# Reordering the DVE and PE work inside each pass of the attention stage: score path earlier, accumulator adds later, expand ahead of sums

A Trainium2 kernel in raw Bass, reviewed for correctness before it was run.

## The reference

~~~python
import numpy as np
import jax
import jax.numpy as jnp
def _softmax(x, axis=-1):
    return jax.nn.softmax(x, axis=axis)
def _gelu(x):
    return jax.nn.gelu(x, approximate=True)
def _silu(x):
    return jax.nn.silu(x)
def _sigmoid(x):
    return jax.nn.sigmoid(x)
def _layernorm(x, axis=-1, eps=1e-05):
    m = jnp.mean(x, axis=axis, keepdims=True)
    v = jnp.var(x, axis=axis, keepdims=True)
    return (x - m) / jnp.sqrt(v + eps)
def _scatter_add(tgt, idx, src, axis=0):
    return tgt.at[idx].add(src)
def _segment_sum(src, seg, n):
    return jax.ops.segment_sum(src, seg, n)
kernel_name = 'mk_gnn_preln_d2_gnn_r8_8c6726'
def setup_inputs(seed: int=0):
    np.random.seed(seed)
    _w = jnp.asarray
    def _rec_inputs():
        import jax
        import jax.numpy as jnp
        _gk = jax.random.key(seed)
        x = -0.0008691 + 1 * jax.random.normal(jax.random.fold_in(_gk, 1), (6250, 128), jnp.float32)
        _s = jax.random.randint(jax.random.fold_in(_gk, 2), (50000,), 0, 6250, jnp.int32)
        _d = jax.random.randint(jax.random.fold_in(_gk, 3), (50000,), 0, 6250, jnp.int32)
        _loop = jnp.arange(6250, dtype=jnp.int32)
        src = jnp.concatenate([_s, _d, _loop])
        dst = jnp.concatenate([_d, _s, _loop])
        _o = jnp.argsort(dst, stable=True)
        src = src[_o]
        dst = dst[_o]
        return (x, src, dst)
    x, src, dst = _rec_inputs()
    def _L0_gnn_setup():
        import jax, jax.numpy as jnp
        import numpy as np
        N_NODES = 1250
        N_EDGES = 80000
        IN_DIM = 128
        OUT_DIM = 128
        key = jax.random.key(seed)
        k1, k2, k3 = jax.random.split(key, 3)
        x = jax.random.normal(k1, (N_NODES, IN_DIM), dtype=jnp.float32)
        edge_index = jax.random.randint(k2, (2, N_EDGES), 0, N_NODES, dtype=jnp.int64)
        W = jax.random.normal(k3, (IN_DIM, OUT_DIM), dtype=jnp.float32) * (1.0 / np.sqrt(IN_DIM))
        b = jnp.zeros((OUT_DIM,), dtype=jnp.float32)
        return {'x': x, 'edge_index': edge_index, 'W': W, 'b': b}
    _L0_gnn_all = _L0_gnn_setup()
    _L0_gnn_in = {k: v for k, v in _L0_gnn_all.items() if k in ('W', 'b')}
    del _L0_gnn_all
    def _L1_gnn_setup():
        import jax, jax.numpy as jnp
        import numpy as np
        D_MODEL = 128
        N_HEADS = 8
        HEAD_DIM = D_MODEL // N_HEADS
        N_NODES = 6250
        N_EDGES = 80000
        key = jax.random.key(seed)
        ks = jax.random.split(key, 10)
        sd = 1.0 / np.sqrt(D_MODEL)
        return {'node_embeds': jax.random.normal(ks[0], (N_NODES, D_MODEL), dtype=jnp.float32), 'edge_index': jax.random.randint(ks[1], (2, N_EDGES), 0, N_NODES, dtype=jnp.int64), 'Wq': jax.random.uniform(ks[2], (D_MODEL, D_MODEL), jnp.float32, -sd, sd), 'bq': jax.random.uniform(ks[3], (D_MODEL,), jnp.float32, -sd, sd), 'Wk': jax.random.uniform(ks[4], (D_MODEL, D_MODEL), jnp.float32, -sd, sd), 'bk': jax.random.uniform(ks[5], (D_MODEL,), jnp.float32, -sd, sd), 'Wv': jax.random.uniform(ks[6], (D_MODEL, D_MODEL), jnp.float32, -sd, sd), 'bv': jax.random.uniform(ks[7], (D_MODEL,), jnp.float32, -sd, sd), 'gamma': jnp.ones((D_MODEL,), jnp.float32), 'beta': jnp.zeros((D_MODEL,), jnp.float32)}
    _L1_gnn_all = _L1_gnn_setup()
    _L1_gnn_in = {k: v for k, v in _L1_gnn_all.items() if k in ('Wq', 'bq', 'Wk', 'bk', 'Wv', 'bv', 'gamma', 'beta')}
    del _L1_gnn_all
    return {'x': x, 'src': src, 'dst': dst, 'L0_gnn_W': _L0_gnn_in['W'], 'L0_gnn_b': _L0_gnn_in['b'], 'L1_gnn_Wq': _L1_gnn_in['Wq'], 'L1_gnn_bq': _L1_gnn_in['bq'], 'L1_gnn_Wk': _L1_gnn_in['Wk'], 'L1_gnn_bk': _L1_gnn_in['bk'], 'L1_gnn_Wv': _L1_gnn_in['Wv'], 'L1_gnn_bv': _L1_gnn_in['bv'], 'L1_gnn_gamma': _L1_gnn_in['gamma'], 'L1_gnn_beta': _L1_gnn_in['beta']}
def reference(x, src, dst, L0_gnn_W, L0_gnn_b, L1_gnn_Wq, L1_gnn_bq, L1_gnn_Wk, L1_gnn_bk, L1_gnn_Wv, L1_gnn_bv, L1_gnn_gamma, L1_gnn_beta):
    import jax
    import jax.numpy as jnp
    def _L0_gnn_ref(x, edge_index, W, b):
        import jax, jax.numpy as jnp
        import numpy as np
        N_NODES = 1250
        N_EDGES = 80000
        IN_DIM = 128
        OUT_DIM = 128
        n = x.shape[0]
        loop = jnp.arange(n, dtype=edge_index.dtype)
        src = jnp.concatenate([edge_index[0], loop])
        dst = jnp.concatenate([edge_index[1], loop])
        xw = x @ W
        ones = jnp.ones(dst.shape, dtype=x.dtype)
        deg = jax.ops.segment_sum(ones, dst, num_segments=n)
        dinv = jnp.where(deg > 0, jax.lax.rsqrt(deg), 0.0)
        norm = dinv[src] * dinv[dst]
        msg = xw[src] * norm[:, None]
        out = jax.ops.segment_sum(msg, dst, num_segments=n) + b
        return jax.nn.relu(out)
    def _L1_gnn_ref(node_embeds, edge_index, Wq, bq, Wk, bk, Wv, bv, gamma, beta):
        import jax, jax.numpy as jnp
        import numpy as np
        D_MODEL = 128
        N_HEADS = 8
        HEAD_DIM = D_MODEL // N_HEADS
        N_NODES = 6250
        N_EDGES = 80000
        num_nodes = node_embeds.shape[0]
        rows, cols = (edge_index[0], edge_index[1])
        src = node_embeds[rows]
        tgt = node_embeds[cols]
        q = (src @ Wq.T + bq).reshape(-1, N_HEADS, HEAD_DIM)
        k = (tgt @ Wk.T + bk).reshape(-1, N_HEADS, HEAD_DIM)
        v = (tgt @ Wv.T + bv).reshape(-1, N_HEADS, HEAD_DIM)
        att = jnp.einsum('ehd,ehd->eh', q, k) / jnp.sqrt(jnp.float32(HEAD_DIM))
        exp_att = jnp.exp(jnp.clip(att, -10.0, 10.0))
        att_sum = jax.ops.segment_sum(exp_att, rows, num_segments=num_nodes)
        att_norm = exp_att / (att_sum[rows] + 1e-08)
        weighted_v = (att_norm[..., None] * v).reshape(-1, D_MODEL)
        out = jax.ops.segment_sum(weighted_v, rows, num_segments=num_nodes)
        out = out + node_embeds
        mu = jnp.mean(out, axis=-1, keepdims=True)
        var = jnp.mean(jnp.square(out - mu), axis=-1, keepdims=True)
        out = (out - mu) * jax.lax.rsqrt(var + 1e-06) * gamma + beta
        return out
    edge_index = jnp.stack([src, dst])
    h = jnp.maximum(_layernorm(x, axis=-1), 0.0)
    x = x + _L0_gnn_ref(h, edge_index, L0_gnn_W, L0_gnn_b)
    h = jnp.maximum(_layernorm(x, axis=-1), 0.0)
    x = x + _L1_gnn_ref(h, edge_index, L1_gnn_Wq, L1_gnn_bq, L1_gnn_Wk, L1_gnn_bk, L1_gnn_Wv, L1_gnn_bv, L1_gnn_gamma, L1_gnn_beta)
    return x
_drawn_inputs = setup_inputs
def setup_inputs(seed=0):
    import zlib
    import numpy as np
    out = dict(_drawn_inputs(seed))
    spreads = {'L0_gnn_b': (0.0, 0.1), 'L1_gnn_gamma': (1.0, 0.2), 'L1_gnn_beta': (0.0, 0.1)}
    factors = {'L1_gnn_Wq': 5.994, 'L1_gnn_bq': 8.0, 'L1_gnn_Wk': 5.966, 'L1_gnn_bk': 8.0}
    for name, (base, spread) in spreads.items():
        noise = np.random.default_rng([zlib.crc32(name.encode()), seed]).standard_normal(out[name].shape)
        drawn = base * np.exp(spread * noise) if base else spread * noise
        out[name] = jnp.asarray(drawn.astype(out[name].dtype))
    for name, factor in factors.items():
        out[name] = (out[name] * factor).astype(out[name].dtype)
    return out
~~~

## The kernel before

This version passed the check below.

Parts that the change does not touch are left out, as marked.

~~~python
import concourse.bass as bass
from concourse import mybir
from contextlib import ExitStack
F32, F16, BF16 = mybir.dt.float32, mybir.dt.float16, mybir.dt.bfloat16
I32, U16 = mybir.dt.int32, mybir.dt.uint16
ALU = mybir.AluOpType
ACT = mybir.ActivationFunctionType
AX = mybir.AxisListType
ds = bass.ds
P = 128
D = 128
HEADS, HD = 8, 16
NODES, EDGES = 6250, 106250
NB = -(-NODES // P)
QUAD = 4
NODE_QUADS = -(-NB // QUAD)
LAST_QUAD = NB - (NODE_QUADS - 1) * QUAD
HALF_QUADS = NODE_QUADS // 2
NT = NODE_QUADS * QUAD
SPAN = 8
GROUPS = 4
BODY = SPAN * GROUPS
BODIES = -(-EDGES // (P * BODY))
ET = BODIES * BODY
EG = BODIES * GROUPS
LAST_TILE, LAST_FILL = EDGES // P, EDGES % P
HALF, HALVES = P // 2, 2 * NB
BATCH, SLOTS = 16, 2
ROUNDS = ET // (BATCH * SLOTS)
EARLY = 21
Y_ENDS = [6, 17, 32, NT]
Y_PARTS = len(Y_ENDS)
RANK_BODIES, RANKS = 5, 2 * -(-NB // 10)
RANK_START = 5
SORT_BODIES = BODIES - RANK_BODIES
SORTS = -(-ET // (SORT_BODIES * GROUPS))
V2S = SORTS - 1
SORT_T = SORTS * GROUPS * SORT_BODIES
PART_BODIES = [SORT_BODIES - SORT_BODIES // 2, SORT_BODIES // 2]
LAST_SORTS = [max(1, min(SORTS, LAST_TILE + 1 - (SORT_T - (GROUPS - k) * SORTS))) for k in range(GROUPS)]
CUT = PART_BODIES[0] * GROUPS * SORTS
PARTS, TILES = [slice(0, CUT), slice(CUT, SORT_T)], [CUT, SORT_T - CUT]
WIDTH = [-(-n // 8) * 8 for n in (NB + CUT, NB + (LAST_TILE + 1 - CUT) + NB)]
QUADS = 4
GROUP = QUAD * QUADS
FETCHED = GROUP - QUAD
PASSES = -(-sum(WIDTH) // FETCHED)
ST = -(-(PASSES + 1) * FETCHED // P) * P
FT = -(-(PASSES + 1) * QUAD // P) * P
WINDOWS = 3
META = 8
ROW = 2 * P + META
MSG = D + HEADS
NOWHERE = 131072.0
LIN = 16
MID = 255
EPS_H, EPS_OUT, EPS_SUM = 1e-5, 1e-6, 1e-8
def build(nc, x_in, src_in, dst_in, src_by_lane_in, dst_by_lane_in, dst_rows_in, w0_in, b0_in, wqkv_in, bqkv_in, gamma_in, beta_in,
          y_tab, kv_tab, tile_tab, out):
    ctx = ExitStack()
    def sb(name, shape, dt=F32):
        return ctx.enter_context(nc.sbuf_tensor(name, shape, dt))
    def sem(name):
        return ctx.enter_context(nc.semaphore(name))
# ... lines 65 to 73 left out
    with ctx:
# ... lines 75 to 121 left out
        with ExitStack() as c1, nc.Block() as block:
            def sb1(name, shape, dt=F32):
                return c1.enter_context(nc.sbuf_tensor(name, shape, dt))
            def ps1(name, shape):
                return c1.enter_context(nc.psum_tensor(name, shape, F32))
# ... lines 127 to 210 left out
            bucket_hot, off_ready = sem("bucket_hot"), sem("off_ready")
            y_part = lambda n: slice(Y_ENDS[n - 1] if n > 0 else 0, Y_ENDS[n])
            @block.sync
            def _(sp):
# ... lines 215 to 260 left out
            def _(v):
# ... lines 262 to 411 left out
                def edges(i, beside):
                    lows, highs, mores = tables(i)
                    for k in range(GROUPS):
# ... lines 415 to 418 left out
                        with v.If(hi > lo):
# ... lines 420 to 428 left out
                            more_hots(i, k, hi, more)
                        v.wait_ge(sum_done[(k - 2) % GROUPS], i + (1 if k < 2 else 2))
                        v.wait_ge(rel_set, i * GROUPS + k + 1)
                        one_hots(hot[:, k % 2, :, :], rel[:, k, :]).then_inc(hot_ready[k], 1)
                        beside(k, 0)
                        v.wait_ge(hot_ready[k], i + 2)
                        v.wait_ge(acc_done[(k - 2) % GROUPS], i + 1)
                        v.wait_ge(sum_done[before], i + (1 if k == 0 else 2))
                        add_first(lows[k], before)
                        if k < GROUPS - 1:
                            relative(i, k + 1, lows[k + 2])
                        else:
                            relative(i + 1, 0, lows[k + 2])
                        beside(k, 1)
# ... lines 443 to 493 left out
                for part in range(2):
                    def sort_body(n, sorts):
                        def move(k, half):
                            if k == 0 and half == 0:
# ... lines 498 to 502 left out
                                v.wait_ge(cols_staged, n * 2 + 2)
                            v.wait_ge(moved[(k - 2) % GROUPS], n + (1 if k < 2 else 2))
                            last = None
                            for m in (range(sorts[k] // 2), range(sorts[k] // 2, sorts[k]))[half]:
# ... lines 507 to 568 left out
            def _(act):
# ... lines 570 to 623 left out
                def values(n, sorts):
                    act.wait_ge(cols_staged, n * 2 + 2)
                    for k in range(GROUPS):
                        act.wait_ge(v1_ready[(k - 2) % GROUPS], n + (1 if k < 2 else 2))
                        for m in range(sorts[k]):
                            last = nc.scalar.activation(sort_t[:, k % 2, m, :], iota_h[:, 0:P], ACT.Abs,
                                                        bias=minus[:, LO, k * SORTS + m:k * SORTS + m + 1])
                        last.then_inc(t_ready, 1)
                        act.wait_ge(t_ready, n * GROUPS + k + 1)
                        act.wait_ge(moved[(k - 2) % GROUPS], n + (1 if k < 2 else 2))
                        for m in range(sorts[k]):
                            c = k * SORTS + m
                            for to, v in ((sort_v1, V1),) if m < V2S else ((sort_v1, V1), (sort_v2, V2)):
                                last = nc.scalar.activation(to[:, k % 2, m, :], sort_t[:, k % 2, m, :], ACT.Relu,
                                                            bias=staged[:, v, c:c + 1], scale=minus[:, v, c:c + 1])
# ... lines 639 to 730 left out
        with ExitStack() as c3, nc.Block() as block:
            def sb3(name, shape, dt=F32):
                return c3.enter_context(nc.sbuf_tensor(name, shape, dt))
            def ps3(name, shape):
                return c3.enter_context(nc.psum_tensor(name, shape, F32))
# ... lines 736 to 741 left out
            TG = ST // P
# ... lines 743 to 746 left out
            LOW, HIGH, TIDX, NARROW, RANK, BEFORE, MOVE, FILL = range(8)
# ... lines 748 to 769 left out
            BIAS_ROWS = 2 * 32 + 1
            REST_PAIR = (HALF_QUADS - 1) // 2
# ... lines 772 to 805 left out
            def _(act):
# ... lines 807 to 835 left out
                def passes_in_order():
                    by_pass = lambda tab, per_pass: tab[:, 0:(PASSES + 1) * per_pass].rearrange("p (i k) -> p i k", k=per_pass)
                    here, ahead = slice(0, PASSES + 1), slice(1, PASSES + 2)
                    act.wait_ge(tables_in, 16 * 3)
                    for to, of in ((pass_tab[:, ahead, 0:QUAD], by_pass(fetched_tab, FETCHED)[:, :, 2 * QUAD:FETCHED]),
                                   (pass_tab[:, ahead, QUAD:2 * QUAD], by_pass(filled_tab, QUAD)),
                                   (pass_tab[:, here, 2 * QUAD:GROUP], by_pass(fetched_tab, FETCHED)[:, :, 0:2 * QUAD]),
                                   (pass_tab[:, ahead, GROUP:GROUP + 1], by_pass(low_tab, QUAD)[:, :, QUAD - 1:QUAD]),
                                   (pass_tab[:, here, GROUP + 1:GROUP + QUAD], by_pass(low_tab, QUAD)[:, :, 0:QUAD - 1])):
                        nc.scalar.activation(to, of, ACT.Copy)
# ... lines 846 to 1028 left out
        with ExitStack() as c4, nc.Block() as block:
            def sb4(name, shape, dt=F32):
                return c4.enter_context(nc.sbuf_tensor(name, shape, dt))
            def ps4(name, shape):
                return c4.enter_context(nc.psum_tensor(name, shape, F32))
# ... lines 1034 to 1036 left out
            hot = flat_x[:, GROUP * 2 * D:GROUP * 3 * D].rearrange("p (u k d) -> p u k d", u=QUADS, k=QUAD)
            hotT, prod = (by_tile[:, n * 2 * QUAD * P:(n + 1) * 2 * QUAD * P].rearrange("p (s k d) -> p s k d", s=2, k=QUAD) for n in range(2))
            from_low = weights[:, 0:QUAD * P]
            from_src = [weights[:, QUAD * P:2 * QUAD * P], flat_x[:, GROUP * 3 * D:GROUP * 3 * D + QUAD * P]]
            minus_lane = sb4("minus_lane", [P, 1])
            lanes = sb4("window_lanes", [P, WINDOWS])
            hot_low = sb4("hot_low", [P, WINDOWS, QUAD * P])
            att = sb4("att", [P, 2, QUAD * HEADS])
            attc = sb4("attc", [P, 2, QUAD * HEADS])
            msg = sb4("msg", [P, QUADS, QUAD, MSG])
            ps_off = ps4("ps_off", [P, QUAD * P])
            ps_kv = ps4("ps_kv", [P, 2, 2 * D])
            ps_q = [ps4(f"ps_q{k}", [P, QUAD, D]) for k in range(2)]
            ps_m = [[ps4(f"ps_m{k}{g}", [P, 2, 256]) for g in range(2)] for k in range(2)]
            per_quad = lambda name, quads=QUADS: [sem(f"kv_{name}{u}") for u in range(quads)]
            idx_set, rows_in, hot_ready, hotT_ready, q_ready = (
                per_quad("idx_set", QUADS - 1), per_quad("rows_in", QUADS - 1), per_quad("hot_ready"), per_quad("hotT_ready"),
                per_quad("q_ready"))
            src_in, off_made, lane_set = [sem(f"kv_src_in{n}") for n in range(2)], sem("kv_off_made"), sem("kv_lane_set")
            prod_done, clip_done, w_ready, msg_ready, sum_done, acc_done = (
                per_quad("prod_done"), per_quad("clip_done"), per_quad("w_ready"), per_quad("msg_ready"),
                per_quad("sum_done"), per_quad("acc_done"))
            att_done = sem("att_done")
            tile_added = sem("tile_added")
            low_in, hot_low_ready, fill_done, filled = (
                sem("low_in"), sem("hot_low_ready"), sem("fill_done"), sem("filled"))
            def of_pass(engine, i, part):
                return loads(engine, pass_tab[0:1, ds(i, 1), part].rearrange("p i k -> p (i k)"), NB - 1)
            def columns(i, u):
                return ds(i * FETCHED + u * QUAD, QUAD) if u < QUADS - 1 else ds(ST + i * QUAD, QUAD)
            def passes_of(engine):
                return loads(engine, passes_tab[0:1, 0:1], PASSES, 1)[0]
            def load_low(engine, i):
                rows_of_quad = tile_tab[ds(ST + i * QUAD, QUAD), P:2 * P]
                engine.dma_start(from_low.rearrange("p (k d) -> p k d", k=QUAD),
                                 rows_of_quad.unsqueeze(0).to_broadcast([P, QUAD, P])).then_inc(low_in, 16)
            @block.sync
            def _(sp):
                def load_src(i, u, after=sp.wait_ge):
                    after(off_made, i * QUADS + u + 1)
                    first = i * FETCHED + u * QUAD if u < QUADS - 1 else ST + i * QUAD
                    sp.dma_start(from_src[u % 2].rearrange("p (k d) -> p k d", k=QUAD),
                                 tile_tab[ds(first, QUAD), 0:P].unsqueeze(0).to_broadcast([P, QUAD, P])).then_inc(src_in[u % 2], 16)
                passes = passes_of(mybir.EngineType.SP)
                with sp.Fori(0, passes) as i:
                    for u in range(QUADS):
                        load_src(i, u)
                for u in range(QUADS - 1):
                    load_src(passes, u, lambda semaphore, value: wait_positive(sp, semaphore, value))
            @block.gpsimd
            def _(pool):
                with pool.Fori(0, passes_of(mybir.EngineType.Pool)) as i:
                    for u in range(QUADS - 1):
                        pool.wait_ge(msg_ready[u], i + 1)
                        pool.wait_ge(idx_set[u], i + 1)
                        pool.nop(nofuse=True)
                        for k in range(QUAD):
                            pool.indirect_dma_start(
                                out=rows[:, u, k, :], out_offset=None, in_=kv_tab,
                                in_offset=bass.IndirectOffsetOnAxis(ap=idx[:, u, k:k + 1], axis=0),
                            ).then_inc(rows_in[u], 16)
            @block.vector
            def _(v):
                for u in range(QUADS):
                    v.sem_inc(msg_ready[u], 1)
                    v.sem_inc(prod_done[u], 1)
                    v.sem_inc(acc_done[u], 1)
                def one_hot(i, u):
                    nc.vector.tensor_tensor(hot[:, u, :, :],
                                            iota[:, 1:P + 1].unsqueeze(1).to_broadcast([P, QUAD, P]),
                                            src_t[:, columns(i, u)].unsqueeze(2).to_broadcast([P, QUAD, P]),
                                            ALU.is_equal).then_inc(hot_ready[u], 1)
                def hots_of_low(i):
                    v.wait_ge(low_in, (i + 1) * 16)
                    v.wait_ge(fill_done, i * QUAD)
                    for w in range(WINDOWS):
                        last = nc.vector.tensor_scalar(hot_low[:, w, :], from_low, lanes[:, w:w + 1], None, ALU.is_equal)
                    last.then_inc(hot_low_ready, 1)
                def products(i, u):
                    if u < QUADS - 1:
                        v.wait_ge(rows_in[u], (i + 1) * (16 * QUAD))
                    else:
                        v.wait_ge(filled, (i + 1) * 2)
                    v.wait_ge(q_ready[u], i + 1)
                    nc.vector.tensor_tensor(prod[:, u % 2, :, :], ps_q[u % 2][:, :, :], rows[:, u, :, 0:D],
                                            ALU.mult).then_inc(prod_done[u], 1)
                def scores(i, u):
                    v.wait_ge(prod_done[u], i + 2)
                    nc.vector.tensor_reduce(att[:, u % 2, :], prod[:, u % 2, :, :].rearrange("p t (h c) -> p (t h) c", c=HD),
                                            AX.X, ALU.add).then_inc(att_done, 1)
                def clip(i, u):
                    v.wait_ge(att_done, i * QUADS + u + 1)
                    nc.vector.tensor_scalar(attc[:, u % 2, :], att[:, u % 2, :], -40.0, 40.0, ALU.max, ALU.min)\
                        .then_inc(clip_done[u], 1)
                def values(i, u):
                    v.wait_ge(w_ready[u], i + 1)
                    nc.vector.tensor_tensor(
                        msg[:, u, :, 0:D].rearrange("p t (h c) -> p t h c", c=HD),
                        rows[:, u, :, D:2 * D].rearrange("p t (h c) -> p t h c", c=HD),
                        msg[:, u, :, D:MSG].unsqueeze(3).to_broadcast([P, QUAD, HEADS, HD]),
                        ALU.mult).then_inc(msg_ready[u], 1)
                def add_sums(i, u, k, b):
                    if k == 0:
                        v.wait_ge(sum_done[u], i + 1)
                    if k > 0:
                        v.wait_ge(tile_added, i * (QUADS * (QUAD - 1)) + u * (QUAD - 1) + k)
                    elif u > 0:
                        v.wait_ge(acc_done[u - 1], i + 2)
                    else:
                        v.wait_ge(acc_done[QUADS - 1], i + 1)
                    nc.vector.tensor_tensor(acc[:, ds(b, 1), :], acc[:, ds(b, 1), :],
                                            ps_m[u % 2][k // 2][:, k % 2:k % 2 + 1, 0:MSG],
                                            ALU.add).then_inc(tile_added if k < QUAD - 1 else acc_done[u], 1)
                def run_pass(i, begun):
                    buckets = of_pass(mybir.EngineType.DVE, i, slice(0 if begun else 2 * QUAD, GROUP))
                    for u in range(QUADS):
                        def tile_sums(k):
                            if u >= 2:
                                add_sums(i, u - 2, k, buckets[(u if begun else u - 2) * QUAD + k])
                            elif begun:
                                add_sums(i - 1, u + 2, k, buckets[u * QUAD + k])
                        if u > 0:
                            values(i, u - 1)
                        elif begun:
                            values(i - 1, QUADS - 1)
                        tile_sums(0)
                        products(i, u)
                        tile_sums(1)
                        if u == 2:
                            hots_of_low(i + 1)
                        scores(i, u)
                        tile_sums(2)
                        clip(i, u)
                        one_hot(i if u < 2 else i + 1, (u + 2) % QUADS)
                        tile_sums(3)
                nc.vector.tensor_scalar(minus_lane[:, :], lane[:, :], -1.0, -1.0, ALU.mult, ALU.add).then_inc(lane_set, 1)
                then(nc.vector.tensor_scalar(lanes[:, :], iota[:, 0:WINDOWS], float(P), lane[:, :], ALU.mult, ALU.add))
                v.wait_ge(low_in, 16)
                for w in range(WINDOWS):
                    last = nc.vector.tensor_scalar(hot_low[:, w, :], from_low, lanes[:, w:w + 1], None, ALU.is_equal)
                last.then_inc(hot_low_ready, 1)
                one_hot(0, 0)
                one_hot(0, 1)
                run_pass(0, False)
                with v.If(passes_of(mybir.EngineType.DVE) > 1):
                    passes = passes_of(mybir.EngineType.DVE)
                    with v.Fori(1, passes) as i:
                        run_pass(i, True)
                last_pass = v.alloc_register()
                v.reg_alu(last_pass, loads(mybir.EngineType.DVE, passes_tab[0:1, 1:2], PASSES - 1)[0], 0, ALU.max)
                end = v.snap(last_pass, min_val=0, max_val=PASSES - 1)
                buckets = of_pass(mybir.EngineType.DVE, end + 1, slice(0, 2 * QUAD))
                values(end, QUADS - 1)
                for k in range(QUAD):
                    add_sums(end, 2, k, buckets[k])
                one_hot(end + 1, 2)
                for k in range(QUAD):
                    add_sums(end, 3, k, buckets[QUAD + k])
                v.wait_ge(low_in, (end + 3) * 16)
                v.nop(nofuse=True)
            @block.scalar
            def _(act):
                act.sem_inc(off_made, 2)
                def set_idx(i, u):
                    nc.scalar.activation(idx[:, u, :], dst_t[:, columns(i, u)], ACT.Copy).then_inc(idx_set[u], 1)
                def copy_filled(i, half):
                    act.wait_ge(fill_done, i * QUAD + half * 2 + 2)
                    act.wait_ge(msg_ready[QUADS - 1], i + 1)
                    nc.scalar.activation(rows[:, QUADS - 1, half * 2:half * 2 + 2, :], ps_kv[:, :, :], ACT.Copy).then_inc(filled, 1)
                def distance(i, u):
                    act.wait_ge(src_in[u % 2], i * (16 * QUADS // 2) + 16 * (u // 2 + 1))
                    if u > 0:
                        act.wait_ge(hotT_ready[u - 1], i + 1)
                    elif not (isinstance(i, int) and i == 0):
                        act.wait_ge(hotT_ready[QUADS - 1], i)
                    nc.scalar.activation(ps_off[:, :], from_src[u % 2], ACT.Abs, bias=minus_lane[:, :]).then_inc(off_made, 1)
                def hot_of_src(i, u):
                    act.wait_ge(off_made, i * QUADS + u + 3)
                    if u >= 2:
                        act.wait_ge(q_ready[u - 2], i + 1)
                    elif not (isinstance(i, int) and i == 0):
                        act.wait_ge(q_ready[u + 2], i)
                    nc.scalar.activation(hotT[:, u % 2, :, :], ps_off[:, :].rearrange("p (k d) -> p k d", k=QUAD), ACT.Relu,
                                         bias=1.0, scale=-1.0).then_inc(hotT_ready[u], 1)
                load_low(act, 0)
                for u in range(QUADS - 1):
                    set_idx(0, u)
                nc.scalar.activation(warm[:, :], ones[:, 0:1], ACT.Exp)
                act.wait_ge(hot_low_ready, 1)
                load_low(act, 1)
                act.wait_ge(lane_set, 1)
                for u in range(2):
                    distance(0, u)
                    hot_of_src(0, u)
                distance(0, 2)
                copy_filled(0, 0)
                with act.Fori(0, passes_of(mybir.EngineType.Activation)) as i:
                    for u in range(QUADS):
                        hot_of_src(i if u < 2 else i + 1, (u + 2) % QUADS)
                        if u == 2:
                            copy_filled(i, 1)
                        act.wait_ge(clip_done[u], i + 1)
                        act.wait_ge(acc_done[u], i + 1)
                        nc.scalar.activation(msg[:, u, :, D:MSG], attc[:, u % 2, :].rearrange("p (t h) -> p t h", h=HEADS),
                                             ACT.Exp, scale=0.25).then_inc(w_ready[u], 1)
                        distance(i if u < 1 else i + 1, (u + 3) % QUADS)
                        if u < QUADS - 1:
                            set_idx(i + 1, u)
                        else:
                            act.wait_ge(hot_low_ready, i + 2)
                            load_low(act, i + 2)
                    copy_filled(i + 1, 0)
            @block.tensor
            def _(pe):
                def expand(i, u, buckets):
                    pe.wait_ge(hotT_ready[u], i + 1)
                    pe.wait_ge(prod_done[(u - 2) % QUADS], i + 2 if u >= 2 else i + 1)
                    for k in range(QUAD):
                        last = nc.tensor.matmul(ps_q[u % 2][:, k, :], hotT[:, u % 2, k, :], q[:, ds(buckets[k], 1), :],
                                                start=True, stop=True)
                    last.then_inc(q_ready[u], 1)
                def sums(i, u):
                    pe.wait_ge(hot_ready[u], i + 1)
                    pe.wait_ge(msg_ready[u], i + 2)
                    pe.wait_ge(acc_done[(u - 2) % QUADS], i + 2 if u >= 2 else i + 1)
                    for k in range(QUAD):
                        last = nc.tensor.matmul(ps_m[u % 2][k // 2][:, k % 2, 0:MSG], hot[:, u, k, :], msg[:, u, k, :],
                                                start=True, stop=True)
                    last.then_inc(sum_done[u], 1)
                def fill(i, k, low):
                    low = nc.s_assert_within(low, 0, NB - WINDOWS,
                                             skip_runtime_bounds_check_because="the chip takes the minimum of it and of this bound")
                    if k == 0:
                        pe.wait_ge(hot_low_ready, i + 1)
                    if k % 2 == 0 and not (isinstance(i, int) and i == 0 and k == 0):
                        pe.wait_ge(filled, i * 2 + k // 2)
                    for w in range(WINDOWS):
                        last = nc.tensor.matmul(ps_kv[:, k % 2, :], hot_low[:, w, k * P:(k + 1) * P], kv_s[:, ds(low + w, 1), :],
                                                start=w == 0, stop=w == WINDOWS - 1)
                    last.then_inc(fill_done, 1)
                begun = of_pass(mybir.EngineType.PE, 0, slice(2 * QUAD, GROUP + QUAD))
                expand(0, 0, begun[0:QUAD])
                expand(0, 1, begun[QUAD:2 * QUAD])
                for k in range(QUAD - 1):
                    fill(0, k, begun[2 * QUAD + 1 + k])
                with pe.Fori(0, passes_of(mybir.EngineType.PE)) as i:
                    ahead = of_pass(mybir.EngineType.PE, i + 1, slice(0, GROUP + QUAD))
                    for u in range(QUADS):
                        sums(i, u)
                        fill(i if u < 1 else i + 1, (u + 3) % QUADS, ahead[GROUP + u])
                        expand(i if u < 2 else i + 1, (u + 2) % QUADS, ahead[u * QUAD:(u + 1) * QUAD])
        with ExitStack() as c5, nc.Block() as block:
            den = c5.enter_context(nc.sbuf_tensor("den", [P, NT, HEADS], F32))
            scaled, summed, agg, first_normed, normed, weighed, stored = (
                sem("scaled"), sem("summed"), sem("agg4"),
                sem("first_normed"), sem("normed"), sem("weighed"), sem("stored"))
            norms_before = 3
            half, rest = slice(0, HALF_QUADS * QUAD), slice(HALF_QUADS * QUAD, NT)
            assert NODE_QUADS % 2 == 1 and HALF_QUADS % 2 == 0
            @block.vector
            def _(v):
                then(nc.vector.tensor_scalar(den[:, :, :], acc[:, :, D:MSG], EPS_SUM, None, ALU.add))
                then(nc.vector.reciprocal(den[:, :, :], den[:, :, :]))
                def divide(n, tiles):
                    part = ds(n * QUAD, tiles)
                    by_head = acc[:, part, 0:D].rearrange("p j (h c) -> p j h c", c=HD)
                    nc.vector.tensor_tensor(by_head, by_head, den[:, part, :].unsqueeze(3).to_broadcast([P, tiles, HEADS, HD]),
                                            ALU.mult).then_inc(scaled, 1)
                def statistics(n, tiles):
                    v.wait_ge(summed, n + 1)
                    part = ds(n * QUAD, tiles)
                    for k in range(tiles):
                        nc.vector.bn_stats(stats[:, part, :][:, k:k + 1, :], h[:, part, :][:, k:k + 1, :]).then_inc(agg, 1)
                def divide_ahead(i):
                    for n in (i * 2, i * 2 + 1):
                        divide(n + 2, QUAD)
                        statistics(n, QUAD)
                def normalise(n, part):
                    v.wait_ge(std_done, norms_before + n + 1)
                    then(nc.vector.reciprocal(rstd[:, part], rstd[:, part]))
                    nc.vector.scalar_tensor_tensor(out=nbias[:, part], in0=mean[:, part], scalar=-1.0, in1=rstd[:, part],
                                                   op0=ALU.mult, op1=ALU.mult).then_inc(norm_ready, 1)
                divide(0, QUAD)
                divide(1, QUAD)
                with v.Fori(0, HALF_QUADS // 2 + 1) as i:
                    divide_ahead(i)
                normalise(0, half)
                with v.Fori(HALF_QUADS // 2 + 1, (NODE_QUADS - 3) // 2) as i:
                    divide_ahead(i)
                divide(NODE_QUADS - 1, LAST_QUAD)
                statistics(NODE_QUADS - 3, QUAD)
                statistics(NODE_QUADS - 2, QUAD)
                statistics(NODE_QUADS - 1, LAST_QUAD)
                def normal(n):
                    j = n * QUAD
                    nc.vector.tensor_scalar(h[:, ds(j, 1), :], h[:, ds(j, 1), :], rstd[:, ds(j, 1)], nbias[:, ds(j, 1)],
                                            ALU.mult, ALU.add).then_inc(first_normed, 1)
                def weigh(n, tiles, first):
                    if first:
                        v.wait_ge(first_normed, n + (1 - HALF_QUADS))
                    if not first or tiles > 1:
                        v.wait_ge(normed, n + 1)
                    part = ds(n * QUAD, tiles)
                    nc.vector.tensor_tensor(h[:, part, :], h[:, part, :], gamma[:, :].unsqueeze(1).to_broadcast([P, tiles, D]),
                                            ALU.mult).then_inc(weighed, 1)
                def two_quads(i, tiles, first_odd, first_even, ahead):
                    weigh(i * 2 + 1, QUAD, first_odd)
                    if ahead:
                        normal(i * 2 + 3)
                        normal(i * 2 + 4)
                    weigh(i * 2 + 2, tiles, first_even)
                weigh(0, QUAD, False)
                last_pair = NODE_QUADS // 2 - 1
                for i in range(HALF_QUADS // 2 - 1):
                    if i == HALF_QUADS // 2 - 2:
                        normalise(1, rest)
                        v.wait_ge(norm_ready, norms_before + 2)
                        normal(HALF_QUADS)
                    two_quads(i, QUAD, False, False, False)
                two_quads(HALF_QUADS // 2 - 1, QUAD, False, True, True)
                with v.Fori(HALF_QUADS // 2, last_pair) as i:
                    two_quads(i, QUAD, True, True, True)
                two_quads(last_pair, LAST_QUAD, True, True, False)
            @block.gpsimd
            def _(pool):
                def add_input(n, tiles):
                    pool.wait_ge(scaled, n + 1)
                    part = ds(n * QUAD, tiles)
                    nc.gpsimd.tensor_tensor(h[:, part, :], h[:, part, :], acc[:, part, 0:D], ALU.add).then_inc(summed, 1)
                with pool.Fori(0, HALF_QUADS + 2) as n:
                    add_input(n, QUAD)
                pool.wait_ge(agg, HALF_QUADS * QUAD)
                moments(nc.gpsimd, pool_then, EPS_OUT, half).then_inc(var_ready, 1)
                with pool.Fori(HALF_QUADS + 2, NODE_QUADS - 1) as n:
                    add_input(n, QUAD)
                add_input(NODE_QUADS - 1, LAST_QUAD)
                pool.wait_ge(agg, NB)
                moments(nc.gpsimd, pool_then, EPS_OUT, rest).then_inc(var_ready, 1)
                def add_to_out(n, tiles):
                    pool.wait_ge(weighed, n + 1)
                    part = ds(n * QUAD, tiles)
                    nc.gpsimd.dma_start(out[:, part, :], h[:, part, :], accum_op=ALU.add).then_inc(stored, 16)
                with pool.Fori(0, NODE_QUADS - 1) as n:
                    add_to_out(n, QUAD)
                add_to_out(NODE_QUADS - 1, LAST_QUAD)
                pool.wait_ge(stored, 16 * NODE_QUADS)
            @block.scalar
            def _(act):
                nc.scalar.activation(warm[:, :], ones[:, 0:1], ACT.Sqrt)
                def deviation(n, part):
                    act.wait_ge(var_ready, norms_before + n + 1)
                    nc.scalar.activation(rstd[:, part], rstd[:, part], ACT.Sqrt).then_inc(std_done, 1)
                    act.wait_ge(norm_ready, norms_before + n + 1)
                def normal(n, tiles):
                    part = ds(n * QUAD, QUAD)
                    for k in tiles:
                        one = slice(k, k + 1)
                        last = nc.scalar.activation(h[:, part, :][:, one, :], h[:, part, :][:, one, :], ACT.Identity,
                                                    bias=nbias[:, part][:, one], scale=rstd[:, part][:, one])
                    last.then_inc(normed, 1)
                deviation(0, half)
                with act.Fori(0, HALF_QUADS) as n:
                    normal(n, range(QUAD))
                deviation(1, rest)
                with act.Fori(HALF_QUADS, NODE_QUADS - 1) as n:
                    normal(n, range(1, QUAD))
                if LAST_QUAD > 1:
                    normal(NODE_QUADS - 1, range(1, LAST_QUAD))
def kernel(**inputs):
    import numpy as np
    import concourse.bacc as bacc
    from concourse.bass_utils import run_bass_kernel_spmd as run
    def lanes(a, count):
        a = np.concatenate([a, np.repeat(a[-1:], count * P - len(a), axis=0)])
        return np.ascontiguousarray(np.swapaxes(a.reshape(count, P, *a.shape[1:]), 0, 1))
    def by_lane(a, pad):
# ... lines 1413 to 1432 left out
    args = {n: nc.dram_tensor(n, a.shape, mybir.dt.from_np(a.dtype), kind="ExternalInput").ap() for n, a in arrays.items()}
    args["y_tab"] = nc.dram_tensor("y_tab", (NB * P, D), F32, kind="Internal").ap()
    args["tile_tab"] = nc.dram_tensor("tile_tab", (ST + FT, ROW), F32, kind="Internal").ap()
    args["kv_tab"] = nc.dram_tensor("kv_tab", (NB * P, 2 * D), F32, kind="Internal").ap()
    args["out"] = nc.dram_tensor("out", (P, NB, D), F32, kind="ExternalOutput").ap()
# ... lines 1438 to 1441 left out
~~~

## The change

Each pass of the attention stage runs four quads through a pipeline: expand q by source, multiply with k, reduce to scores, clip, exponentiate, weigh v, and sum into the accumulator. The change leaves fewer accumulator adds between `products` and `clip` on the vector engine. It issues `products`, `one_hot` and `scores` first and moves most accumulator adds behind `clip`. On the tensor engine, `expand` for the quad two steps ahead now goes before `sums`, so the next `products` need not wait for the current quad's sums and fill.

~~~diff
--- before.py
+++ after.py
@@ -1158,18 +1158,17 @@
                         if u > 0:
                             values(i, u - 1)
                         elif begun:
                             values(i - 1, QUADS - 1)
-                        tile_sums(0)
                         products(i, u)
-                        tile_sums(1)
+                        one_hot(i if u < 2 else i + 1, (u + 2) % QUADS)
+                        scores(i, u)
                         if u == 2:
                             hots_of_low(i + 1)
-                        scores(i, u)
-                        tile_sums(2)
+                        tile_sums(0)
                         clip(i, u)
-                        one_hot(i if u < 2 else i + 1, (u + 2) % QUADS)
-                        tile_sums(3)
+                        for k in range(1, QUAD):
+                            tile_sums(k)
                 nc.vector.tensor_scalar(minus_lane[:, :], lane[:, :], -1.0, -1.0, ALU.mult, ALU.add).then_inc(lane_set, 1)
                 then(nc.vector.tensor_scalar(lanes[:, :], iota[:, 0:WINDOWS], float(P), lane[:, :], ALU.mult, ALU.add))
                 v.wait_ge(low_in, 16)
                 for w in range(WINDOWS):
@@ -1281,11 +1280,11 @@
                     fill(0, k, begun[2 * QUAD + 1 + k])
                 with pe.Fori(0, passes_of(mybir.EngineType.PE)) as i:
                     ahead = of_pass(mybir.EngineType.PE, i + 1, slice(0, GROUP + QUAD))
                     for u in range(QUADS):
+                        expand(i if u < 2 else i + 1, (u + 2) % QUADS, ahead[u * QUAD:(u + 1) * QUAD])
                         sums(i, u)
                         fill(i if u < 1 else i + 1, (u + 3) % QUADS, ahead[GROUP + u])
-                        expand(i if u < 2 else i + 1, (u + 2) % QUADS, ahead[u * QUAD:(u + 1) * QUAD])
         with ExitStack() as c5, nc.Block() as block:
             den = c5.enter_context(nc.sbuf_tensor("den", [P, NT, HEADS], F32))
             scaled, summed, agg, first_normed, normed, weighed, stored = (
                 sem("scaled"), sem("summed"), sem("agg4"),
~~~

## The check

The check is the build for the chip, then a run in the instruction-level simulator with its race detector on. The run must end, and the outputs must be finite and agree with the reference within bounds. The ways it can end:

A. it passes
B. a data race: two accesses to the same memory (SBUF, PSUM or DRAM) that nothing orders, a PSUM bank conflict among them
C. a semaphore race: a wait that different increments can meet, or an increment or clear that is not ordered with a wait and can change what the wait sees
D. deadlock or hang: instructions wait on each other for ever, whether the build finds the cycle, the simulator stops, or the run times out
E. NaN or inf turns up in an output or on the way
F. wrong values: finite, but they differ from the reference by more than the check allows
G. a read of memory that was never written or still holds another tile's data, or an access out of bounds
H. the build refuses the kernel: no space, an operand or instruction that the hardware rules do not allow, or a check of the builder such as low-precision accumulation
I. the chip stops the program with an error

## The review, before the run

**Riskiest: reuse of `hot[:, u]`.** There is one `hot` slot per quad. DVE writes it in `one_hot` and PE reads it in `sums` (`hot[:, u, k, :]`). RAW is covered by `pe.wait_ge(hot_ready[u], i + 1)`. `one_hot` contains no wait for the WAR side, so that order must come from waits DVE has already made.

At step u, `one_hot(i if u < 2 else i + 1, (u + 2) % QUADS)` overwrites the slot of quad (u-2)%4. That is the same quad whose sums `tile_sums(0)` collects, and `add_sums` with k == 0 holds `v.wait_ge(sum_done[u], i + 1)`. In the old order `tile_sums(0)` preceded `one_hot`, so the read was known to be finished. In the new order `one_hot` precedes `tile_sums(0)`.

A second guard could be `products(i, u)`, which waits on `q_ready[u]`. In the old PE order, `expand(i, 2)` followed `sums(i, 0)`, so `q_ready[2] >= i+1` implied that `sums(i, 0)` was done. The new PE order in trip i is `expand(i,2)`, `sums(i,0)`, `fill(i,3)`. `q_ready[2]` now says nothing about `sums(i,0)`. Either move alone would be safe; together they remove both guards.

Trace pass 0, u = 2, where `one_hot(1, 0)` writes `hot[:, 0]`:
- `values(0,1)` waits `w_ready[1] >= 1`. ACT gave that after `clip_done[1]` and the preset `acc_done[1]`; its earlier waits involve only `fill(0,0)`, `fill(0,1)` and expands.
- `products(0,2)` waits `rows_in[2] >= 64` and `q_ready[2] >= 1`. PE posts the latter before `sums(0,0)`.
- `hots_of_low(1)` waits `fill_done >= 4`, and `fill(0,3)` does follow `sums(0,0)`. It now stands after `one_hot`.
- No `tile_sums` has run before this point in pass 0.

So nothing orders PE's read in `sums(0,0)` before DVE's write.

The other steps are the same:
- u=0 writes slot 2 against `sums(i-1,2)`; `expand(i,0)` precedes it.
- u=1 writes slot 3 against `sums(i-1,3)`; `expand(i,1)` precedes it, and `copy_filled(i,0)` reaches only `fill(i,1)`.
- u=3 writes slot 1 against `sums(i,1)`; `filled` reaches only `fill(i,3)`, which comes before it.

In time, PE may usually finish first, so values could still be right. A race detector that follows semaphores does not depend on that.

**Deadlock.** `expand(i,2)` needs `hotT_ready[2]` and `prod_done[0] >= i+2`; both come from step 0 work that does not need `sums(i,0)`. `fill(i+1,0)` needs `hot_low_ready >= i+2` from DVE step 2, which needs `q_ready[2]` and `fill(i,3)`, both earlier on PE. `clip` now sits behind only `tile_sums(0)`, whose `sum_done` comes from an earlier PE step. No cycle found.

**Checked and safe:**
- `ps_q`: `expand` still waits `prod_done[(u - 2) % QUADS]`, so a bank is never rewritten while `products` reads it.
- `ps_m`: `sums` waits `acc_done[(u - 2) % QUADS]`; the parities use different banks.
- `acc`: the `tile_added` and `acc_done` chain is unchanged, k still runs 0 to 3, and the counts per pass are the same.
- `prod`, `att`, `attc`: DVE order plus `att_done` and `w_ready` cover reuse two quads later.
- `hotT`: ACT waits `q_ready` of the quad two back.
- `hot_low`, `ps_kv`: the `fill_done`, `filled` and `hot_low_ready` counts are unchanged.
- `msg`: the Exp write waits `acc_done[u] >= i+1`, which follows the old `sums`.
- `hot_ready`: only DVE increments it, in order, so `>= i+1` cannot be met by a wrong source.
- The tail's `one_hot(end + 1, 2)` follows `add_sums(end, 2, 0, …)`, so it is ordered.
- Shapes, dtypes, space and arithmetic do not change.

**Least trusted:** the moved `one_hot` together with the moved `expand`.

Chances: A 6%, B 86%, C 3%, D 2%, E 0.5%, F 1.5%, G 0.5%, H 0.3%, I 0.2%.

Forecast: B.

## The result

The version failed with a data race.

~~~text
RaceCondition: Single-core race (core 0)
WRITE(x) without proper synchronization with prior op READ(x) which is PE instruction #3995, but this WRITE is only synchronized with PE instructions through #3994.
Prior Instruction I-7734 :  PE Matmult wait:S[kv_acc_done2]>=R[PE_tmp_7670] out=[dt.float32@ps_m00_set:[[512, 128], [1, 136]]] in=[dt.float32@msg_set:[[2176, 128], [1, 136]], dt.float32@x_set+4096:[[6656, 128], [1, 128]]] start_tensor_calc=True stop_tensor_calc=True tile_size=(128, 128) tile_position=(0, 0) 
Current Instruction I-6811 : DVE TensorTensor out=[dt.float32@x_set+4096:[[6656, 128], [1, 512]]] in=[dt.float32@iota_set+1:[[512, 128], [0, 4], [1, 128]], dt.float32@src_t_set+12:[[1408, 128], [1, 4], [0, 128]]] op=AluOpType.is_equal  update:S[kv_hot_ready0]++1
~~~

## The repair

A later version passed the same check. Against the failing version:

~~~diff
--- before.py
+++ after.py
@@ -1154,47 +1154,45 @@
                             if u >= 2:
                                 add_sums(i, u - 2, k, buckets[(u if begun else u - 2) * QUAD + k])
                             elif begun:
                                 add_sums(i - 1, u + 2, k, buckets[u * QUAD + k])
                         if u > 0:
                             values(i, u - 1)
                         elif begun:
                             values(i - 1, QUADS - 1)
                         products(i, u)
-                        one_hot(i if u < 2 else i + 1, (u + 2) % QUADS)
+                        one_hot(i if u < QUADS - 1 else i + 1, (u + 1) % QUADS)
                         scores(i, u)
                         if u == 2:
                             hots_of_low(i + 1)
                         tile_sums(0)
                         clip(i, u)
                         for k in range(1, QUAD):
                             tile_sums(k)
                 nc.vector.tensor_scalar(minus_lane[:, :], lane[:, :], -1.0, -1.0, ALU.mult, ALU.add).then_inc(lane_set, 1)
                 then(nc.vector.tensor_scalar(lanes[:, :], iota[:, 0:WINDOWS], float(P), lane[:, :], ALU.mult, ALU.add))
                 v.wait_ge(low_in, 16)
                 for w in range(WINDOWS):
                     last = nc.vector.tensor_scalar(hot_low[:, w, :], from_low, lanes[:, w:w + 1], None, ALU.is_equal)
                 last.then_inc(hot_low_ready, 1)
                 one_hot(0, 0)
-                one_hot(0, 1)
                 run_pass(0, False)
                 with v.If(passes_of(mybir.EngineType.DVE) > 1):
                     passes = passes_of(mybir.EngineType.DVE)
                     with v.Fori(1, passes) as i:
                         run_pass(i, True)
                 last_pass = v.alloc_register()
                 v.reg_alu(last_pass, loads(mybir.EngineType.DVE, passes_tab[0:1, 1:2], PASSES - 1)[0], 0, ALU.max)
                 end = v.snap(last_pass, min_val=0, max_val=PASSES - 1)
                 buckets = of_pass(mybir.EngineType.DVE, end + 1, slice(0, 2 * QUAD))
                 values(end, QUADS - 1)
                 for k in range(QUAD):
                     add_sums(end, 2, k, buckets[k])
-                one_hot(end + 1, 2)
                 for k in range(QUAD):
                     add_sums(end, 3, k, buckets[QUAD + k])
                 v.wait_ge(low_in, (end + 3) * 16)
                 v.nop(nofuse=True)
             @block.scalar
             def _(act):
                 act.sem_inc(off_made, 2)
                 def set_idx(i, u):
                     nc.scalar.activation(idx[:, u, :], dst_t[:, columns(i, u)], ACT.Copy).then_inc(idx_set[u], 1)
~~~

## Which parts matter

Each of these was run through the same check:

- only the part of the repair at lines 1163 to 1163 (from `one_hot(i if u < 2 else i + 1, (u + 2) % QUADS)`) of the failing version: failed with a data race ("RaceCondition: Single-core race (core 0) / WRITE(x) without proper synchronization with prior op WRITE(x) which is DVE instruction #2806, but this WRITE is only synchronized with DVE instructions through #2804. / Prior Instruction I-6770 : DVE TensorTensor out=[dt.float32@x_set+4608:[[6656, 128], [1, 512]]] in=[dt.float32@iota_set+1:[[512, 128], [0, 4], [1, 128]], dt.float32@src_t_set+4:[[1408, 128], [1, 4], [0, 128]]] op=AluOpType.is_equal  update:S[kv_hot_ready1]++1")
- only the part of the repair at lines 1178 to 1178 (from `one_hot(0, 1)`) of the failing version: failed with a data race, as before
- only the part of the repair at lines 1191 to 1191 (from `one_hot(end + 1, 2)`) of the failing version: failed with a data race, as before
- the repair without its part at lines 1163 to 1163 (from `one_hot(i if u < 2 else i + 1, (u + 2) % QUADS)`) of the failing version: failed with a data race, as before
- the repair without its part at lines 1178 to 1178 (from `one_hot(0, 1)`) of the failing version: failed with a data race ("RaceCondition: Single-core race (core 0) / WRITE(x) without proper synchronization with prior op WRITE(x) which is DVE instruction #2806, but this WRITE is only synchronized with DVE instructions through #2804. / Prior Instruction I-6770 : DVE TensorTensor out=[dt.float32@x_set+4608:[[6656, 128], [1, 512]]] in=[dt.float32@iota_set+1:[[512, 128], [0, 4], [1, 128]], dt.float32@src_t_set+4:[[1408, 128], [1, 4], [0, 128]]] op=AluOpType.is_equal  update:S[kv_hot_ready1]++1")
- the repair without its part at lines 1191 to 1191 (from `one_hot(end + 1, 2)`) of the failing version: passed the check

## Why

**The fault.** `hot` has one slot per quad. DVE fills a slot in `one_hot`, and PE reads it in `sums`. `one_hot` has no wait of its own, so the overwrite is ordered only by waits that DVE has already made.

At step u the failing version calls `one_hot(i if u < 2 else i + 1, (u + 2) % QUADS)`. That slot belongs to the quad two steps back, whose `sums` the same step is about to collect. Two things used to order the write after the read at every step that reuses a slot (at u = 2 the `fill_done` wait in `hots_of_low` was a third, and it now stands behind `one_hot` too):
- `tile_sums(0)` came before it and waits `v.wait_ge(sum_done[u], i + 1)` for that quad. The change moved it behind `one_hot`.
- `products` waits `q_ready[u]`, and `expand` came after `sums` on PE. The change moved `expand` ahead of `sums`.

**The message.** The write goes to `x_set+4096`. `GROUP * 2 * D` is 4096, so this is slot 0. It reads `src_t_set+12`; `columns(1, 0)` is 1 × 12 + 0 = 12. The instruction is therefore `one_hot(1, 0)`, issued in `run_pass(0, False)` at u = 2.

The prior read is a matmul from `x_set+4096`, 128 wide, into `ps_m00`, waiting on `kv_acc_done2`. That is the k = 0 matmul of `sums(i, 0)`. The only such call that can come before `one_hot(1, 0)` is in PE trip 0.

In that trip PE runs `expand(0, 2)` and then `sums(0, 0)`. DVE's newest knowledge of PE is `q_ready[2]`, attached to the last matmul of `expand(0, 2)`. This fits "only synchronized with PE instructions through #3994" when the read is #3995. That #3994 is this matmul is inferred from the code, not printed.

**The repair.** Two hunks are needed, and together they suffice.
- `one_hot(i if u < QUADS - 1 else i + 1, (u + 1) % QUADS)` writes the slot of the quad three steps back. The previous step's `tile_sums(0)` already waited for that quad's `sum_done`. For example, step 3 writes slot 0 after step 2 ran `add_sums(i, 0, 0, …)`. Step 0 of pass i writes slot 1 after step 3 of pass i - 1 waited `sum_done[1] >= i`. `products` gives a second order: `expand(i, 3)` still follows `sums(i, 0)` on PE. Without this hunk the run fails as before.
- Removing the prologue's `one_hot(0, 1)` is the consequence of that shift. Step 0 of pass 0 now issues `one_hot(0, 1)` itself. With both present, slot 1 (`x_set+4608`) is written twice, and the waits between (`rows_in[0]` and `q_ready[0]` in `products`) do not cover the first write. Both runs that moved the call but kept the prologue line failed with exactly that write-after-write. By the code, the surplus increment would also leave `hot_ready[1]` one ahead (not run by itself).

Removing `one_hot(end + 1, 2)` is tidying: the repair without it passed. No `sums` reads that result, and the write follows `add_sums(end, 2, 0, …)`, so it is ordered.

This is a cure, not a silenced check. The overwrite now stands behind a semaphore that PE raises after its last read of the slot. The cost is that the one-hot is made one step ahead instead of two. PE is still held by `pe.wait_ge(hot_ready[u], i + 1)`.

**Not settled.** Only the step-2 collision of pass 0 was reported. By the code, the other steps lack the order in the same way once a slot is reused. That either reordering alone would have been safe follows from the code but was not run. Putting `tile_sums(0)` back ahead of `one_hot` should also restore the order (not run).

## On a chip

Yes, it could do harm: if DVE overwrites the slot while `sums` still reads it, source one-hots of the next pass select rows for this pass's messages, and the accumulator gets finite wrong sums with no error. The Trainium skill, "Trainium Architecture — The Big Picture", calls unsynchronised access to the same memory by two engines a real hazard. Whether the two accesses would actually meet in time is not shown.

## The review in hindsight

The review was right and named the very pair that the tool reported: `one_hot(1, 0)` at u = 2 of pass 0 against PE's read in `sums(0,0)`.

The deciding step was asking what orders the overwrite when `one_hot` "contains no wait for the WAR side". It found two guards and checked each against its own half of the diff. "Either move alone would be safe; together they remove both guards" is the core of the matter, though neither single move was run.

It also went through the other possible orderings, including `hots_of_low(1)`, which waits for a fill that follows `sums(0, 0)` but stands after the write. Its note that the tail's `one_hot(end + 1, 2)` is ordered agrees with the run that kept that line and passed.

One sentence lacks support: "In time, PE may usually finish first". Nothing in the code or the runs gives timings for the two engines.

## What to carry to other kernels

When a write carries no wait of its own, list the earlier waits on that engine that order it after the last read of the slot. Check them again whenever instructions are reordered on either engine, since two moves that each look safe can together remove every guard. A semaphore attached to one matmul says nothing about a matmul issued after it. When a prefetch distance changes, adjust the prologue with it: here the call left over in the prologue became a second, unordered write of the same slot.
